# A change to a kernel

A Trainium2 kernel in raw Bass. Each change is traced through the code before it is run; then its result is given, and at the end why.

## The kernel

This version passes the check below. Parts that the changes do not touch are left out, as marked.

~~~python
from contextlib import ExitStack
import concourse.bass as bass
from concourse import mybir
F32 = mybir.dt.float32
F16 = mybir.dt.float16
I32 = mybir.dt.int32
U32 = mybir.dt.uint32
ALU = mybir.AluOpType
ACT = mybir.ActivationFunctionType
AX = mybir.AxisListType
RMAX = bass.bass_isa.ReduceOp.max
P = 128
EPS = 1e-5
EXPONENT_AT = 23
def build(nc, x, src, dst, w1l, w1r, b1, w2l, w2r, b2, router_w, ew1, eb1, ew2, eb2, out):
    N, D = x.shape
    E = src.shape[0]
# ... lines 18 to 36 stand in the diff
    MAX_TILES = (TOPK * N) // P + NE
    MIN_TILES = (TOPK * N) // P
    YS_TILES = MAX_TILES + 1
# ... lines 40 to 46 stand in the diff
        def sem(name):
            return ctx.enter_context(nc.semaphore(name))
        bank = [ctx.enter_context(nc.psum_tensor(f"bank{i}", [P, 512], F32)) for i in range(4, 8)]
        counts_ps = ctx.enter_context(nc.psum_tensor("counts_ps", [P, 4, 512], F32))
# ... lines 51 to 54 left out
        xs_dram = nc.dram_tensor("xs_dram", (NE * REGION, D), F32, kind="Internal").ap()
# ... lines 56 to 94 stand in the diff
            n = 1
            for d in shape:
                n *= d
            a = adj_flat[0:parts, used[0]:used[0] + 2 * n].bitcast(dt)
            used[0] += 2 * n
            assert used[0] <= NT * AC - AC
            return a.rearrange("p (a b) -> p a b", b=shape[1]) if len(shape) == 2 else a
        dchunk = early([CHUNK], I32, NCH)
        dchunk_f = early([CHUNK], F32, NCH)
        dnext = early([2], I32, NCH)
# ... lines 105 to 138 stand in the diff
            a = flat[:, used[0]:used[0] + 2 * n].bitcast(dt)
            used[0] += 2 * n
            if len(shape) == 2:
                a = a.rearrange("p (a b) -> p a b", b=shape[1])
            if len(shape) == 3:
                a = a.rearrange("p (a b c) -> p a b c", b=shape[1], c=shape[2])
            return a
# ... lines 146 to 163 left out
        posm = later([TOPK, NE], F32)
        slot_f = later([TOPK], F32)
# ... lines 166 to 172 stand in the diff
            assert moe_used[0] <= NT * AC
# ... lines 174 to 212 left out
        names = ["edges_in", "x_in", "w_in", "consts", "iota", "first_ge", "firsts", "chunk_ix", "chunk_in", "start_ix",
                 "run_in", "keys", "keys_tr", "keys_in", "onehot", "counted", "adj_in", "wsq", "wnorm", "wsum", "wroot",
                 "scaled", "var_in", "rstd_in", "normed", "nrm_tr", "nrm_t_in", "projected", "hi_in", "yz_in", "z_out",
# ... lines 216 to 222 stand in the diff
        y2_in = [sem(f"y2_in{c}") for c in range(NQ)]
        chain = sem("dve_chain")
        xe_in = [sem(f"xe_in{h}") for h in range(2)]
# ... lines 226 to 229 left out
        block = ctx.enter_context(nc.Block())
# ... lines 231 to 236 stand in the diff
        def _(sp):
            sp.dma_start(dchunk, chunks).then_inc(S["edges_in"], 16)
            sp.dma_start(dnext[0:NCH - 1, 0:1], chunks[1:NCH, 0:1]).then_inc(S["edges_in"], 16)
            sp.dma_start(xt[:, :], x[0:P, :]).then_inc(S["x_in"], 16)
            for to, (l, r) in ((w, (w1l, w1r)), (w2_early, (w2l, w2r))):
                sp.dma_start(to[:, :, 0:D], l.rearrange("(k p) n -> p k n", p=P)).then_inc(S["w_in"], 16)
                sp.dma_start(to[:, :, D:2 * D], r.rearrange("(k p) n -> p k n", p=P)).then_inc(S["w_in"], 16)
            for b, v in ((b1b, b1), (b2b, b2)):
                sp.dma_start(b[:, :], v.rearrange("(a n) -> a n", a=1).to_broadcast((P, D))).then_inc(S["w_in"], 16)
            with sp.Fori(0, NT - 2) as t:
# ... lines 247 to 249 left out
                sp.dma_start(tile_rows(z1_dram, t), zt[:, :]).then_inc(S["z_out"], 16)
            sp.wait_ge(S["pad_ok"], 1)
            sp.dma_start(xt[0:LAST, :], x[(NT - 1) * P:N, :]).then_inc(S["x_in"], 16)
            for t in range(NT - 2, NT):
                sp.wait_ge(S["yz_in"], t + 1)
                sp.dma_start(z1_dram[t * P:(t + 1) * P, :], zt[:, :]).then_inc(S["z_out"], 16)
# ... lines 256 to 265 stand in the diff
            sp.dma_start(w[:, :, D:2 * D], w2r.rearrange("(k p) n -> p k n", p=P)).then_inc(S["w_in"], 16)
            sp.wait_ge(S["z_out"], 16 * NT)
            sp.dma_start(zi[:, :], z1_dram[0:P, :]).then_inc(S["z_in"], 16)
            with sp.Fori(0, NT - 1) as t:
                sp.wait_ge(S["h_in"], t + 1)
                sp.dma_start(zi[:, :], tile_rows(z1_dram, t + 1)).then_inc(S["z_in"], 16)
                sp.wait_ge(S["yz_in"], t + 1 + NT)
                sp.dma_start(tile_rows(z2_dram, t), zt[:, :]).then_inc(S["y2_out"], 16)
# ... lines 274 to 317 left out
            pairs = sp.value_load(npair_i[0:1, 0:1], min_val=MIN_PAIRS, max_val=(MAX_TILES + 1) // 2)
# ... lines 319 to 345 left out
        @block.gpsimd
# ... lines 347 to 361 stand in the diff
            for k in range(NG):
# ... lines 363 to 366 left out
            with pool.Fori(0, NT) as t:
                pool.wait_ge(S["var_in"], t + 1)
                g.tensor_tensor(stat[:, 8:9], stat[:, 9:10], stat[:, 10:11], ALU.pow).then_inc(S["rstd_in"], 1)
# ... lines 370 to 381 left out
                pool.sem_inc(S["pool_held"], 1)
# ... lines 383 to 395 left out
            pairs = pool.value_load(npair_i[0:1, 0:1], min_val=MIN_PAIRS, max_val=(MAX_TILES + 1) // 2)
# ... lines 397 to 402 left out
            def gather(t, s):
                pool.wait_ge(S["gix_in"], t + 1)
                pool.sem_inc(S["pool_held"], 1)
# ... lines 406 to 409 left out
            gather(0, 0)
# ... lines 411 to 445 stand in the diff
            count = [0]
            base = [0]
            def link(ins):
                count[0] += 1
# ... lines 450 to 455 stand in the diff
            dve.wait_ge(S["edges_in"], 32)
# ... lines 457 to 470 stand in the diff
            for q, a in zip(wsq, (w[:, :, :], w2_early)):
                v.tensor_tensor(q, a, a, ALU.mult).then_inc(S["wsq"], 1)
            dve.wait_ge(S["chunk_in"], 16 * NG)
            for k in range(NG):
# ... lines 475 to 481 stand in the diff
            v.tensor_reduce(scl[:, 0:1], bank[3][:, 0:D], AX.X, ALU.max)
            v.tensor_reduce(scl[:, 1:3], bank[3][:, :].rearrange("p (s n) -> p s n", s=2), AX.X, ALU.add)
            v.tensor_reduce(scl[:, 3:4], bank[1][:, 0:D], AX.X, ALU.max)
            v.tensor_reduce(scl[:, 4:5], b1sq, AX.X, ALU.add).then_inc(S["wsum"], 1)
# ... lines 486 to 496 left out
            dve.wait_ge(S["run_in"], 32 * NG)
# ... lines 498 to 503 left out
            link(v.scalar_tensor_tensor(key_f, blk_i, float(WD), rel, ALU.mult, ALU.add))
# ... lines 505 to 517 stand in the diff
                link(v.bn_stats(stat[:, 0:6], xt[:, :]))
                dve.sem_inc(S["held"], 1)
                link(v.bn_aggr(stat[:, 6:8], stat[:, 0:6]))
                v.tensor_scalar(stat[:, 9:10], stat[:, 7:8], EPS, None, ALU.add).then_inc(S["var_in"], 1)
# ... lines 522 to 527 left out
            def split_y(t, out_, bias, scale):
                dve.wait_ge(S["hi_in"], t + 1)
                v.scalar_tensor_tensor(out_[0], bank[1][:, 0:D], scale, out_[1], ALU.mult, ALU.subtract)
                v.tensor_tensor(zt[:, :], bank[1][:, D:2 * D], bias, ALU.add).then_inc(S["yz_in"], 1)
# ... lines 532 to 534 left out
            s1 = scl_i[:, 8:9].bitcast(F32)
# ... lines 536 to 549 stand in the diff
                    dve.wait_ge(S["z_out"], 16 * t)
                split_y(t, yrow(t), b1b[:, :], s1)
            phase1(0, True)
            per = 2
            with dve.Fori(1, NT - 1) as t:
                start = count[0]
                base[0] = (t - 1) * per
# ... lines 557 to 559 left out
            count[0] += per * (NT - 3)
# ... lines 561 to 573 stand in the diff
                def then(ins, at=0):
                    n[0] += 1
                    ins.then_inc(S["all_keys"], 1)
# ... lines 577 to 583 stand in the diff
                v.tensor_copy(edge_dst, edge_i).then_inc(S["all_free"], 1)
                dve.wait_ge(S["all_in"], 32)
# ... lines 586 to 589 left out
                with dve.Fori(0, NW) as wi:
                    at, before = wi * 5, n[0]
# ... lines 592 to 599 left out
                    dve.sem_inc(S["held"], 1)
                    with dve.Fori(0, STEPS // 2) as i:
                        for q in range(2):
# ... lines 603 to 622 stand in the diff
                    dve.wait_ge(S["z_out"], 16 * NT)
# ... lines 624 to 643 stand in the diff
            link(v.tensor_scalar(base_e, iota_e, float(REGION), None, ALU.mult))
            link(v.tensor_scalar(rdeg[:, :], rdeg[:, :], i2, None, ALU.mult))
            def x2_and_norm(t, s, first=False, alone=False):
# ... lines 647 to 654 stand in the diff
                link(v.bn_stats(stat[:, 0:6], zt[:, :]))
                dve.sem_inc(S["held"], 1)
                link(v.bn_aggr(stat[:, 6:8], stat[:, 0:6]))
                v.tensor_scalar(stat[:, 9:10], stat[:, 7:8], EPS, None, ALU.add).then_inc(S["var_in"], 1)
# ... lines 659 to 670 left out
                dve.sem_inc(S["held"], 1)
# ... lines 672 to 753 left out
            v.tensor_scalar(npair_i[:, 0:1], npair_i[:, 1:2], 1, None, ALU.logical_shift_right).then_inc(S["table"], 1)
# ... lines 755 to 764 left out
            pairs = dve.value_load(npair_i[0:1, 0:1], min_val=MIN_PAIRS, max_val=(MAX_TILES + 1) // 2)
# ... lines 766 to 815 left out
        def _(pe):
            te = nc.tensor
# ... lines 818 to 825 stand in the diff
                for k in range(KD):
                    last = te.matmul(b[:, :], ones[:, :], q[:, k, :], start=(k == 0), stop=(k == KD - 1))
# ... lines 828 to 839 stand in the diff
                last.then_inc(S["nrm_tr"], 1)
            def project(t):
                pe.wait_ge(S["nrm_t_in"], t + 1)
                pe.wait_ge(S["yz_in"], t)
                for k in range(KD):
# ... lines 845 to 865 stand in the diff
                                last = te.matmul(bank[1][:, :], nrm_t[:, k * P:(k + 1) * P], w[:, k, :],
                                                 start=(k == 0), stop=(k == KD - 1))
                            last.then_inc(S["projected"], 1)
# ... lines 869 to 920 stand in the diff
            project(2 * NT - 1)
            def route(t, s, step, rows=P):
                if step == 0:
                    pe.wait_ge(S["normed"], t + 1 + NT)
                    pe.wait_ge(S["nrm_t_in"], t + 2 * NT)
                    for k in range(KD):
                        last = te.transpose(bank[0][:, k * P:(k + 1) * P], tok[s][:, k * P:(k + 1) * P], ident[:, :])
                    last.then_inc(S["nrm_tr"], 1)
                if step == 1:
                    pe.wait_ge(S["nrm_t_in"], t + 1 + 2 * NT)
                    for k in range(KD):
                        last = te.matmul(bank[1][:, 0:NE], nrm_t[:, k * P:(k + 1) * P], rw_t[:, k, :],
                                         start=(k == 0), stop=(k == KD - 1))
                    last.then_inc(S["logits"], 1)
                if step == 2:
                    pe.wait_ge(S["masks"], t + 1)
                    te.matmul(bank[3][:, 0:NE], tri[0:rows, :], both[0:rows, :], start=True, stop=True)
                    te.matmul(bank[3][:, NE:2 * NE], ones[0:rows, :], both[0:rows, :], start=True, stop=True
                              ).then_inc(S["prefix"], 1)
# ... lines 940 to 956 stand in the diff
            pe.wait_ge(S["rw_in"], 16 * KD)
            pe.wait_ge(S["iota"], 6)
# ... lines 959 to 972 left out
            pairs = pe.value_load(npair_i[0:1, 0:1], min_val=MIN_PAIRS, max_val=(MAX_TILES + 1) // 2)
# ... lines 974 to 998 left out
        def _(act):
            a = nc.scalar
# ... lines 1001 to 1006 stand in the diff
                a.activation(nrm_t[:, :], bank[0][:, 0:D], func).then_inc(S["nrm_t_in"], 1)
# ... lines 1008 to 1031 stand in the diff
                with act.Fori(0, NW) as wi:
# ... lines 1033 to 1036 left out
                act.wait_ge(S["all_kept"], NW + 1)
                act.sem_inc(S["all_done"], 1)
            def phase2(t, first=False):
                turn(t + NT, ACT.Relu)
                if not first:
                    act.wait_ge(S["y2_out"], 32 * t)
                high(t + NT, yo[:, D:2 * D], scl_i[:, 9:10].bitcast(F32))
# ... lines 1044 to 1046 left out
            def phase3(t):
                act.wait_ge(S["nrm_tr"], t + 1 + 2 * NT)
# ... lines 1049 to 1055 stand in the diff
            pairs = act.value_load(npair_i[0:1, 0:1], min_val=MIN_PAIRS, max_val=(MAX_TILES + 1) // 2)
            def turn_rows():
                for h in range(2):
                    a.activation(xe_t[h], counts_ps[:, h, 0:D], ACT.Copy).then_inc(S["xe_t_in"], 1)
            act.wait_ge(S["xe_tr"], 1)
# ... lines 1061 to 1088 left out
~~~

## The check

Each version is built for the chip and then run in the instruction-level simulator with its race detector on. The run must end, and the outputs must be finite and agree with the reference within bounds. A version can fail by a data race, a semaphore race, a deadlock, NaN or inf, wrong values, a read of memory that it has not written, or a refusal by the build. The simulator fills memory that was never written with NaN and refuses most reads of bytes that still belong to an earlier tile. The race detector takes semaphore waits and drains, with what follows from them, as order. Queue order serves between TensorE's matmuls and transposes, except in the row-tile case below; on another engine it does not order a compute instruction's write after an earlier compute instruction's read, whatever the distance. It also counts as data races, when nothing orders them, two engines on one PSUM bank and 32-partition quadrant, reads included; two matmuls from different row tiles of one tiling mode into one bank and quadrant; and two Pool instructions in which different Q7 cores both read or both write the same 16 partitions, the cores being counted from each operand's start partition. A wait on an engine's compute instruction covers its earlier compute instructions. Most reads of SBUF or PSUM bytes last written under another tensor's name are refused, padding included.

## Change 1, to the kernel above

~~~diff
--- before.py
+++ after.py
@@ -18,19 +18,22 @@
     KD = D // P
     NT = -(-N // P)
     LAST = N - (NT - 1) * P
-    WD = 12
+    WD = 4
     KEYS = NT * WD
-    WPG = 88
-    NG = 3
-    NW = NG * WPG
-    NPAIR = NW // 2
-    RUN = 250
-    JE = RUN // 2
-    PAIRS_PER_TILE = 4
-    CHUNK = 400
+    GW = 8
+    HALF = 4
+    TILE_GROUPS = P // (GW * WD)
+    NW = -(-N // (GW * WD)) * GW
+    NGROUP = NW // GW
+    WPP = 112
+    NG = NW // WPP
+    RUN = 125
+    FIRSTS = 4
+    CHUNK = FIRSTS * RUN
     NCH = E // CHUNK
+    ALL_COLS = 400
+    ALL_ROWS = E // ALL_COLS
     AC = NT * P
-    YW = 2 * D + 2
     NE = router_w.shape[0]
     TOPK = 2
     REGION = N + P + (-(N + P)) % 16
@@ -40,7 +43,8 @@
     SPARE = YS_TILES - MIN_TILES
     MIN_PAIRS = (TOPK * N) // P // 2
     NTAB = MAX_TILES + 5
-    assert NCH <= P and NCH * CHUNK == E and NW * WD >= N and KEYS <= 512 and NW * WD <= AC
+    assert NCH <= P and NCH * CHUNK == E and ALL_ROWS <= P and ALL_ROWS * ALL_COLS == E
+    assert NW == NG * WPP and N <= NW * WD <= AC and KEYS <= P and GW == 2 * HALF and HALF * P == 512
     with ExitStack() as ctx:
         def sb(name, shape, dt):
             return ctx.enter_context(nc.sbuf_tensor(name, shape, dt))
@@ -56,39 +60,45 @@
         ys_dram = nc.dram_tensor("ys_dram", ((YS_TILES + SPARE) * P, D), F32, kind="Internal").ap()
         ys_rows = ys_dram[0:YS_TILES * P, :]
         adj = sb("adj", [P, NT, AC], F16)
-        y = sb("y", [P, NT, YW], F16)
+        y = sb("y", [P, NT, 2 * D], F16)
         w = sb("w", [P, KD, 2 * D], F32)
         b1b = sb("b1b", [P, D], F32)
         b2b = sb("b2b", [P, D], F32)
         ident = sb("ident", [P, P], F32)
         ones = sb("ones", [P, P], F32)
-        iota_h = sb("iota_h", [P, KEYS], F16)
-        oh_src = sb("oh_src", [P, 2, 4, P], F16)
-        oh_key = sb("oh_key", [P, 2, 4, KEYS], F16)
-        key_t = sb("key_t", [P, 2, NW], F32)
-        lo_t = sb("lo_t", [P, 2, NW], F32)
+        one_h = sb("one_h", [P, 1], F16)
+        iota_4 = sb("iota_4", [P, P, HALF], F16)
+        onehots = sb("onehots", [P, 2 * GW * (P + KEYS)], F16)
+        oh_src = onehots[:, 0:2 * GW * P].rearrange("p (s c) -> p s c", s=2)
+        oh_key = onehots[:, 2 * GW * P:].rearrange("p (s c) -> p s c", s=2)
+        key_t = sb("key_t", [P, 2 * ALL_COLS], F16)
+        lo_t = sb("lo_t", [P, 2 * ALL_COLS], F16)
         rows = sb("rows", [P, 4 * D], F32)
         xt, nrm, nrm_t, zi = (rows[:, k * D:(k + 1) * D] for k in range(4))
         zt = sb("zt", [P, D], F32)
         yo = sb("yo", [P, 2 * D], F16)
         stat = sb("stat", [P, 16], F32)
         rdeg = sb("rdeg", [P, NT], F32)
+        rdeg1 = sb("rdeg1", [P, NT], F32)
         scl = sb("scl", [P, 16], F32)
         scl_i = sb("scl_i", [P, 16], I32)
-        flag = sb("flag", [P, 8], F32)
-        flag_all = sb("flag_all", [P, 8], F32)
+        flag = sb("flag", [P, 16], F32)
+        flag_all = sb("flag_all", [P, 16], F32)
         flag_i = sb("flag_i", [P, 2], I32)
-        edge_i = rows[0:NCH, 0:CHUNK].bitcast(I32)
-        edge_lo = rows[0:NCH, 2 * D:2 * D + CHUNK]
-        edge_dst = key_t[0:NCH, :, :].rearrange("p a b -> p (a b)")[:, 0:CHUNK]
-        edge_blk = lo_t[0:NCH, :, :].rearrange("p a b -> p (a b)")[:, 0:CHUNK]
+        edge_i = rows[0:ALL_ROWS, 0:ALL_COLS].bitcast(I32)
+        edge_lo = rows[0:ALL_ROWS, 2 * D:2 * D + ALL_COLS]
+        edge_dst = key_t[0:ALL_ROWS, :].bitcast(F32)
+        edge_blk = lo_t[0:ALL_ROWS, :].bitcast(F32)
         w_flat = w[:, :, :].rearrange("p k n -> p (k n)")
-        edge_key = w_flat[0:NCH, 0:CHUNK]
-        edge_rel = w_flat[0:NCH, CHUNK:2 * CHUNK]
-        zero_h = yo[0:NCH, 0:P]
-        window_at = stat[0:NCH, 15:16]
+        edge_key = w_flat[0:ALL_ROWS, 0:ALL_COLS]
+        edge_rel = w_flat[0:ALL_ROWS, ALL_COLS:2 * ALL_COLS]
+        zero_h = yo[0:ALL_ROWS, 0:P]
+        window_at = stat[0:ALL_ROWS, 15:16]
         STEP = 4
-        STEPS = CHUNK // STEP
+        STEPS = ALL_COLS // STEP
+        all_src = oh_src[0:ALL_ROWS, :, 0:STEP * P].rearrange("p s (c k) -> p s c k", c=STEP)
+        all_key = oh_key[0:ALL_ROWS, :, 0:STEP * KEYS].rearrange("p s (c k) -> p s c k", c=STEP)
+        all_iota = iota_4[0:ALL_ROWS, :, 0:1].rearrange("p k a -> p (k a)")
         used = [0]
         adj_flat = adj[:, :, :].rearrange("p b c -> p (b c)")
         def early(shape, dt, parts=P):
@@ -105,34 +115,34 @@
         dnext_f = early([2], F32, NCH)
         falls = early([CHUNK], F32, NCH)
         wstart = early([NW], I32, NCH)
-        below = early([NW], F32, NCH)
-        wlo_i = early([4], I32, WPG)
-        wlo = early([4], F32, WPG)
-        row_f = early([NG], F32, WPG)
-        row_u = early([NG], U32, WPG)
-        crow = early([NG, CHUNK], I32, WPG)
-        cless = early([NG, CHUNK], F32, WPG)
-        start_f = early([NG], F32, WPG)
-        start_u = early([NG], U32, WPG)
-        cnt_f = early([NG], F32, WPG)
-        run_d = early([NG, RUN], I32, WPG)
-        run_s = early([NG, RUN], I32, WPG)
-        rel = early([NG, RUN], F32, WPG)
-        valid = early([NG, RUN], F32, WPG)
-        inside = early([NG, RUN], F32, WPG)
-        blk_i = early([NG, RUN], I32, WPG)
-        lo_i = early([NG, RUN], I32, WPG)
-        key_f = early([NG, RUN], F32, WPG)
-        key1 = early([NG, RUN], F32, WPG)
-        lo1 = early([NG, RUN], F32, WPG)
-        last_in = early([NG], F32, WPG)
-        not_end = early([NG], F32, WPG)
+        below = early([FIRSTS, NW], F32, NCH)
+        wlo_i = early([NG], I32, WPP)
+        wlo = early([NG], F32, WPP)
+        row_f = early([NG], F32, WPP)
+        row_u = early([NG], U32, WPP)
+        crow = early([NG, RUN], I32, WPP)
+        cless = early([NG, RUN], F32, WPP)
+        start_f = early([NG], F32, WPP)
+        start_u = early([NG], U32, WPP)
+        cnt_f = early([NG], F32, WPP)
+        run_d = early([NG, RUN], I32, WPP)
+        run_s = early([NG, RUN], I32, WPP)
+        rel = early([NG, RUN], F32, WPP)
+        valid = early([NG, RUN], F32, WPP)
+        inside = early([NG, RUN], F32, WPP)
+        blk_i = early([NG, RUN], I32, WPP)
+        lo_i = early([NG, RUN], I32, WPP)
+        key_f = early([NG, RUN], F32, WPP)
+        key1 = early([NG, RUN], F32, WPP)
+        lo1 = early([NG, RUN], F32, WPP)
+        last_in = early([NG], F32, WPP)
+        not_end = early([NG], F32, WPP)
+        deg_eq = early([NT * P // WD, WD], F16, RUN)
         b1sq = early([D], F32)
         w2_early = early([KD, 2 * D], F32)
         wsq = [early([KD, 2 * D], F32) for _ in range(2)]
-        oh_flat = oh_key[:, :, :, :].rearrange("p a b c -> p (a b c)")
         oh_used = [0]
-        def later(shape, dt, flat=oh_flat, used=oh_used):
+        def later(shape, dt, flat=onehots, used=oh_used):
             n = 1
             for d in shape:
                 n *= d
@@ -166,7 +176,7 @@
         slot_u = [later([TOPK], U32) for _ in range(2)]
         coef = later([NT, TOPK], F32)
         slots = later([NT, TOPK], U32)
-        assert oh_used[0] <= 2 * 4 * KEYS
+        assert oh_used[0] <= 2 * GW * (P + KEYS)
         moe_used = [0]
         def expert(shape, dt):
             a = later(shape, dt, adj_flat, moe_used)
@@ -216,7 +226,7 @@
                  "agg", "z_in", "h_in", "y2_out", "x2_in", "out_sem", "pad_ok", "flag_in", "flag_all",
                  "tri_in", "rw_in", "u_ready", "u_out", "logits", "top", "expd", "masks", "prefix", "slots", "scattered",
                  "flag_out", "all_in", "all_free", "all_keys", "all_onehot", "all_counted", "all_open", "all_window", "all_kept",
-                 "all_done", "held", "pool_held", "table", "padded", "zeros", "ew_in", "xe_in", "xe_tr", "xe_t_in", "hid", "hb_in", "ge_in", "ge_tr",
+                 "all_done", "deg_eq", "deg_counted", "pe_step", "held", "pool_held", "table", "padded", "zeros", "ew_in", "xe_in", "xe_tr", "xe_t_in", "hid", "hb_in", "ge_in", "ge_tr",
                  "ge_t_in", "ye_ps", "ye_in", "ye_out", "gix_in", "yg_in", "ug_in", "og_in", "og_out"]
         S = {n: sem(n) for n in names}
         NQ = 5
@@ -231,6 +241,7 @@
         runs_src = src[0:E].rearrange("(p c) -> p c", c=RUN)
         runs_dst = dst[0:E].rearrange("(p c) -> p c", c=RUN)
         chunks = dst.rearrange("(p c) -> p c", c=CHUNK)
+        runs_of_dst = dst.rearrange("(p c) -> p c", c=RUN)
         def tile_rows(ap, t):
             return ap[bass.ds(t * P, P), :]
         @block.sync
@@ -256,10 +267,10 @@
             sp.wait_ge(S["flag_out"], 1)
             with sp.If(sp.value_load(flag_i[0:1, 0:1], min_val=0, max_val=1) == 1):
                 sp.wait_ge(S["projected"], NT)
-                sp.wait_ge(S["adj_in"], NPAIR)
-                sp.dma_start(edge_i, chunks).then_inc(S["all_in"], 16)
+                sp.wait_ge(S["adj_in"], NGROUP)
+                sp.dma_start(edge_i, dst.rearrange("(p c) -> p c", c=ALL_COLS)).then_inc(S["all_in"], 16)
                 sp.wait_ge(S["all_free"], 1)
-                sp.dma_start(edge_i, src.rearrange("(p c) -> p c", c=CHUNK)).then_inc(S["all_in"], 16)
+                sp.dma_start(edge_i, src.rearrange("(p c) -> p c", c=ALL_COLS)).then_inc(S["all_in"], 16)
                 sp.wait_ge(S["all_done"], 1)
             sp.wait_ge(S["projected"], NT)
             sp.dma_start(w[:, :, 0:D], w2l.rearrange("(k p) n -> p k n", p=P)).then_inc(S["w_in"], 16)
@@ -347,15 +358,15 @@
         def _(pool):
             g = nc.gpsimd
             g.iota(wstart, [[WD, NW]], base=0, channel_multiplier=0).then_inc(S["iota"], 1)
-            g.iota(wlo_i[:, 0:NG], [[WD * WPG, NG]], base=0, channel_multiplier=WD).then_inc(S["iota"], 1)
-            g.iota(iota_h[:, :], [[1, KEYS]], base=1, channel_multiplier=0,
+            g.iota(wlo_i, [[WD * WPP, NG]], base=0, channel_multiplier=WD).then_inc(S["iota"], 1)
+            g.iota(iota_4[:, :, :], [[1, P], [0, HALF]], base=1, channel_multiplier=0,
                    allow_small_or_imprecise_dtypes=True).then_inc(S["iota"], 1)
             pool.wait_ge(S["consts"], 1)
             g.affine_select(out=ident[:, :], in_=ident[:, :], compare_op=ALU.not_equal, fill=1.0, base=0,
                             pattern=[[-1, P]], channel_multiplier=1).then_inc(S["iota"], 1)
             pool.wait_ge(S["chunk_ix"], 1)
             for k in range(NG):
-                g.indirect_dma_start(crow[:, k, :], None, chunks,
+                g.indirect_dma_start(crow[:, k, :], None, runs_of_dst,
                                      bass.IndirectOffsetOnAxis(ap=row_u[:, k:k + 1], axis=0)
                                      ).then_inc(S["chunk_in"], 16)
             pool.wait_ge(S["start_ix"], 1)
@@ -411,35 +422,35 @@
             with pool.Fori(0, NT // RING) as i:
                 for q in range(RING):
                     gather(i * RING + (q + 1), (q + 1) % RING)
-        def pair_onehots(dve, pair, slot):
-            dve.wait_ge(S["counted"], pair * 2 - 2)
-            pair_onehots_now(pair, slot)
-        def pair_onehots_now(pair, slot):
-            for h in range(2):
-                for j in range(2):
-                    w = pair * 2 + h
-                    nc.vector.tensor_scalar(oh_src[0:JE, slot, 2 * h + j, :], iota_h[0:JE, 0:P],
-                                            lo_t[0:JE, j, bass.ds(w, 1)], None, ALU.is_equal)
-                    last = nc.vector.tensor_scalar(oh_key[0:JE, slot, 2 * h + j, :], iota_h[0:JE, :],
-                                                   key_t[0:JE, j, bass.ds(w, 1)], None, ALU.is_equal)
-                last.then_inc(S["onehot"], 1)
-        def pair_counts(pe, pair, slot):
-            for h in range(2):
-                pe.wait_ge(S["onehot"], pair * 2 + h + 1)
-                for j in range(2):
-                    last = nc.tensor.matmul(counts_ps[:, 2 * slot + h, 0:KEYS], oh_src[0:JE, slot, 2 * h + j, :],
-                                            oh_key[0:JE, slot, 2 * h + j, :], start=(j == 0), stop=(j == 1))
-                last.then_inc(S["counted"], 1)
-        def pair_keep(act, pair, slot):
-            act.wait_ge(S["counted"], pair * 2 + 2)
+        def group_onehots(dve, group, slot):
+            dve.wait_ge(S["counted"], group - 1)
+            group_onehots_now(group, slot)
+        def group_onehots_now(group, slot):
+            for oh, n, of in ((oh_src, P, lo_t), (oh_key, KEYS, key_t)):
+                last = nc.vector.tensor_tensor(
+                    oh[0:RUN, slot, :].rearrange("p (g k w) -> p g k w", g=2, w=HALF),
+                    iota_4[0:RUN, 0:n, :].rearrange("p (g k) w -> p g k w", g=1).to_broadcast((RUN, 2, n, HALF)),
+                    of[0:RUN, bass.ds(group * GW, GW)].rearrange("p (g a w) -> p g a w", g=2, a=1
+                                                                 ).to_broadcast((RUN, 2, n, HALF)), ALU.is_equal)
+            last.then_inc(S["onehot"], 1)
+        def group_counts(pe, group, slot):
+            pe.wait_ge(S["onehot"], group + 1)
+            for g in range(2):
+                stat_g = oh_src[0:RUN, slot, g * HALF * P:(g + 1) * HALF * P].rearrange("p (k w) -> p k w", w=HALF)
+                mov_g = oh_key[0:RUN, slot, g * HALF * KEYS:(g + 1) * HALF * KEYS].rearrange("p (k w) -> p k w", w=HALF)
+                for h in range(HALF):
+                    last = nc.tensor.matmul(counts_ps[:, 2 * slot + g, h * P:h * P + KEYS],
+                                            stat_g[:, :, h:h + 1].rearrange("p k a -> p (k a)"),
+                                            mov_g[:, :, h:h + 1].rearrange("p k a -> p (k a)"), start=True, stop=True)
+            last.then_inc(S["counted"], 1)
+        def group_keep(act, group, slot):
+            act.wait_ge(S["counted"], group + 1)
             nc.scalar.activation(
-                adj[:, :, bass.ds(pair * 2 * WD, 2 * WD)].rearrange("p b (h d) -> p b h d", h=2),
-                counts_ps[:, 2 * slot:2 * slot + 2, 0:KEYS].rearrange("p h (b d) -> p b h d", d=WD),
+                adj[:, :, bass.ds(group * GW * WD, GW * WD)].rearrange("p b (h d) -> p b h d", d=WD),
+                counts_ps[:, 2 * slot:2 * slot + 2, :].rearrange("p g (w c) -> p (g w) c", w=HALF)[:, :, 0:KEYS]
+                .rearrange("p h (b d) -> p b h d", d=WD),
                 ACT.Copy).then_inc(S["adj_in"], 1)
-        PER3 = 32
-        FIRST_TAIL = NT * PAIRS_PER_TILE
-        TAIL = (NPAIR - FIRST_TAIL) // 2
-        assert NPAIR == FIRST_TAIL + 2 * TAIL
+        PER3 = 34
         @block.vector
         def _(dve):
             v = nc.vector
@@ -450,6 +461,7 @@
                 ins.then_inc(chain, 1)
                 dve.wait_ge(chain, base[0] + count[0])
             v.memset(ident[:, :], 0.0).then_inc(S["consts"], 1)
+            v.memset(one_h[:, :], 1.0)
             v.memset(ones[:, :], 1.0).then_inc(S["consts"], 1)
             v.memset(stat[:, 10:11], -0.5)
             v.memset(flag[:, :], 0.0)
@@ -457,14 +469,16 @@
             v.tensor_copy(dchunk_f, dchunk)
             link(v.tensor_copy(dnext_f[0:NCH - 1, 0:1], dnext[0:NCH - 1, 0:1]))
             dve.wait_ge(S["iota"], 3)
-            v.tensor_scalar(below, wstart, dchunk_f[:, 0:1], None, ALU.is_gt).then_inc(S["first_ge"], 1)
-            v.tensor_copy(wlo[:, 0:NG], wlo_i[:, 0:NG])
+            for j in range(FIRSTS):
+                last = v.tensor_scalar(below[:, j, :], wstart, dchunk_f[:, j * RUN:j * RUN + 1], None, ALU.is_gt)
+            last.then_inc(S["first_ge"], 1)
+            v.tensor_copy(wlo, wlo_i)
             v.tensor_tensor(flag[0:NCH - 1, 1:2], dchunk_f[0:NCH - 1, CHUNK - 1:CHUNK], dnext_f[0:NCH - 1, 0:1],
                             ALU.is_gt)
             link(v.tensor_tensor(falls[:, 0:CHUNK - 1], dchunk_f[:, 0:CHUNK - 1], dchunk_f[:, 1:CHUNK], ALU.is_gt))
             v.tensor_reduce(flag[0:NCH, 0:1], falls[:, 0:CHUNK - 1], AX.X, ALU.max)
             dve.wait_ge(S["firsts"], 1)
-            link(v.tensor_scalar(row_f, bank[2][0:WPG, 0:NG], -1.0, 0.0, ALU.add, ALU.max))
+            link(v.tensor_scalar(row_f, bank[2][0:WPP, 0:NG], -1.0, 0.0, ALU.add, ALU.max))
             v.tensor_copy(row_u, row_f).then_inc(S["chunk_ix"], 1)
             dve.wait_ge(S["w_in"], 96)
             v.tensor_tensor(b1sq, b1b[:, :], b1b[:, :], ALU.mult)
@@ -475,7 +489,7 @@
                 ins = v.tensor_scalar(cless[:, k, :], crow[:, k, :], wlo[:, k:k + 1], None, ALU.is_lt)
             link(ins)
             link(v.tensor_reduce(cnt_f, cless, AX.X, ALU.add))
-            link(v.scalar_tensor_tensor(start_f, row_f, float(CHUNK), cnt_f, ALU.mult, ALU.add))
+            link(v.scalar_tensor_tensor(start_f, row_f, float(RUN), cnt_f, ALU.mult, ALU.add))
             link(v.tensor_scalar(start_f, start_f, float(E - RUN), None, ALU.min))
             v.tensor_copy(start_u, start_f).then_inc(S["start_ix"], 1)
             dve.wait_ge(S["wnorm"], 2)
@@ -505,13 +519,23 @@
             link(v.scalar_tensor_tensor(valid, rel, float(WD), inside, ALU.is_lt, ALU.mult))
             v.scalar_tensor_tensor(key1, key_f, 1.0, valid, ALU.add, ALU.mult).then_inc(S["keys"], 1)
             link(v.tensor_scalar(not_end, start_f, float(E - RUN), None, ALU.is_lt))
-            v.scalar_tensor_tensor(flag[0:WPG, 2:2 + NG], rel[:, :, RUN - 1:RUN].rearrange("p g a -> p (g a)"), float(WD),
+            v.scalar_tensor_tensor(flag[0:WPP, 2:2 + NG], rel[:, :, RUN - 1:RUN].rearrange("p g a -> p (g a)"), float(WD),
                                    not_end, ALU.is_lt, ALU.mult).then_inc(S["flag_in"], 1)
-            v.memset(y[:, :, 2 * D:2 * D + 1], 1.0)
+            dve.wait_ge(S["flag_in"], 1)
             dve.wait_ge(S["keys_tr"], 1)
             v.memset(adj[:, :, NW * WD:AC], 0.0)
-            v.tensor_copy(key_t[0:JE, :, :], counts_ps[0:JE, 0:2, 0:NW])
-            link(v.tensor_copy(lo_t[0:JE, :, :], counts_ps[0:JE, 2:4, 0:NW]))
+            v.memset(deg_eq[:, NW:, :], 0.0)
+            for b in range(2):
+                for d in range(WD):
+                    last = v.tensor_scalar(deg_eq[:, HALF * WPP * b:min(HALF * WPP * (b + 1), NW), d:d + 1]
+                                           .rearrange("p w a -> p (w a)"),
+                                           bank[b][0:RUN, 0:min(HALF, NG - HALF * b) * WPP], float(d), None, ALU.is_equal)
+            last.then_inc(S["deg_eq"], 1)
+            for b in range(2):
+                m = min(HALF, NG - HALF * b) * WPP
+                v.tensor_copy(key_t[0:RUN, HALF * WPP * b:HALF * WPP * b + m], counts_ps[0:RUN, b, 0:m])
+                last = v.tensor_copy(lo_t[0:RUN, HALF * WPP * b:HALF * WPP * b + m], counts_ps[0:RUN, 2 + b, 0:m])
+            link(last)
             v.memset(stat[:, 11:12], 0.0).then_inc(S["scaled"], 1)
             def stats(t):
                 dve.wait_ge(S["x_in"], 16 * (t + 1))
@@ -536,14 +560,14 @@
             s2 = scl_i[:, 9:10].bitcast(F32)
             i1 = scl_i[:, 10:11].bitcast(F32)
             i2 = scl_i[:, 11:12].bitcast(F32)
-            def phase1(t, first=False, pairs=PAIRS_PER_TILE):
+            def phase1(t, first=False, groups=TILE_GROUPS):
                 stats(t)
-                for q in range(pairs):
-                    pair = t * PAIRS_PER_TILE + q
+                for q in range(groups):
+                    group = t * TILE_GROUPS + q
                     if first and q < 2:
-                        pair_onehots_now(pair, q % 2)
+                        group_onehots_now(group, q % 2)
                     else:
-                        pair_onehots(dve, pair, q % 2)
+                        group_onehots(dve, group, q % 2)
                     if q == 0:
                         normalise(t, not first)
                 if not first:
@@ -561,13 +585,10 @@
             dve.wait_ge(S["nrm_tr"], NT - 1)
             link(v.memset(xt[:, :], 0.0))
             v.memset(stat[:, 11:12], 0.0).then_inc(S["pad_ok"], 1)
-            phase1(NT - 1)
-            with dve.Fori(0, TAIL) as i:
-                for q in range(2):
-                    pair_onehots(dve, i * 2 + (FIRST_TAIL + q), q)
+            phase1(NT - 1, groups=NGROUP - (NT - 1) * TILE_GROUPS)
             dve.wait_ge(S["flag_all"], 1)
-            link(v.tensor_reduce(flag_all[:, 5:6], flag_all[:, 0:5], AX.X, ALU.max))
-            v.tensor_copy(flag_i[:, 0:1], flag_all[:, 5:6]).then_inc(S["flag_out"], 1)
+            link(v.tensor_reduce(flag_all[:, 15:16], flag_all[:, 0:2 + NG], AX.X, ALU.max))
+            v.tensor_copy(flag_i[:, 0:1], flag_all[:, 15:16]).then_inc(S["flag_out"], 1)
             dve.wait_ge(S["flag_out"], 1)
             with dve.If(dve.value_load(flag_i[0:1, 0:1], min_val=0, max_val=1) == 1):
                 n = [0]
@@ -577,7 +598,7 @@
                     dve.wait_ge(S["all_keys"], at + n[0])
                 dve.wait_ge(S["projected"], NT)
                 dve.wait_ge(S["z_out"], 16 * NT)
-                dve.wait_ge(S["counted"], NW)
+                dve.wait_ge(S["counted"], NGROUP)
                 dve.wait_ge(S["all_in"], 16)
                 then(v.memset(zero_h, 0.0))
                 then(v.memset(window_at, 0.0))
@@ -603,20 +624,23 @@
                             dve.wait_ge(S["all_counted"], wi * STEPS + i * 2 + (q + 1))
                             for c in range(STEP):
                                 col = (i * 2 + q) * STEP + c
-                                v.tensor_scalar(oh_src[0:NCH, q, c, :], iota_h[0:NCH, 0:P],
+                                v.tensor_scalar(all_src[:, q, c, :], all_iota,
                                                 edge_lo[:, bass.ds(col, 1)], None, ALU.is_equal)
-                                last = v.tensor_scalar(oh_key[0:NCH, q, c, :], iota_h[0:NCH, :],
+                                last = v.tensor_scalar(all_key[:, q, c, :], all_iota[:, 0:KEYS],
                                                        edge_key[:, bass.ds(col, 1)], None, ALU.is_equal)
                             last.then_inc(S["all_onehot"], 1)
-            def phase2(t, first=False):
+                dve.wait_ge(S["deg_counted"], 2)
+            dve.wait_ge(S["deg_counted"], 1)
+            link(v.tensor_scalar(rdeg1[:, :], bank[2][:, 0:NT], 1.0, None, ALU.max))
+            link(v.reciprocal(rdeg[:, :], rdeg1[:, :]))
+            link(v.tensor_scalar(rdeg1[:, :], rdeg[:, :], i1, None, ALU.mult))
+            def phase2(t, s):
                 dve.wait_ge(S["agg"], t + 1)
-                link(v.tensor_scalar(stat[:, 9:10], counts_ps[:, 0, D:D + 1], 1.0, None, ALU.max))
-                link(v.reciprocal(stat[:, 8:9], stat[:, 9:10]))
-                v.tensor_copy(rdeg[:, bass.ds(t, 1)], stat[:, 8:9])
-                link(v.tensor_tensor(stat[:, 11:12], stat[:, 8:9], i1, ALU.mult))
                 dve.wait_ge(S["z_in"], 16 * (t + 1))
+                d = rdeg1[:, bass.ds(t, 1)]
+                link(v.scalar_tensor_tensor(zi[:, :], counts_ps[:, s, 0:D], d, zi[:, :], ALU.mult, ALU.add))
                 dve.wait_ge(S["nrm_tr"], t + NT)
-                v.scalar_tensor_tensor(nrm[:, :], counts_ps[:, 0, 0:D], stat[:, 11:12], zi[:, :], ALU.mult, ALU.add
+                v.scalar_tensor_tensor(nrm[:, :], counts_ps[:, s, D:2 * D], d, zi[:, :], ALU.mult, ALU.add
                                        ).then_inc(S["h_in"], 1)
             def phase2_split(t, first=False):
                 if first:
@@ -624,20 +648,23 @@
                 else:
                     dve.wait_ge(S["y2_out"], 32 * t)
                 split_y(t + NT, (yo[:, 0:D], yo[:, D:2 * D]), b2b[:, :], s2)
-            phase2(0)
-            phase2(1)
+            phase2(0, 0)
+            phase2(1, 1)
             phase2_split(0, True)
-            per = 3
-            with dve.Fori(2, NT) as t:
+            phase2(2, 0)
+            phase2_split(1)
+            per = 2
+            with dve.Fori(1, NT // 2) as i:
                 start = count[0]
-                base[0] = (t - 2) * per
-                phase2(t)
-                phase2_split(t - 1)
+                base[0] = (i - 1) * per
+                for q in range(2):
+                    phase2(i * 2 + (q + 1), (q + 1) % 2)
+                    phase2_split(i * 2 + q)
                 assert count[0] - start == per
             base[0] = 0
-            count[0] += per * (NT - 3)
+            count[0] += per * (NT // 2 - 2)
             phase2_split(NT - 1)
-            dve.wait_ge(S["counted"], NW)
+            dve.wait_ge(S["counted"], NGROUP)
             v.memset(tri, 1.0).then_inc(S["tri_in"], 1)
             dve.wait_ge(S["iota"], 5)
             link(v.tensor_copy(iota_e, iota_ei))
@@ -647,8 +674,10 @@
                 dve.wait_ge(S["agg"], t + 1 + NT)
                 dve.wait_ge(S["z_in"], 16 * (t + 1 + NT))
                 dve.wait_ge(S["x_in"], 16 * (t + 1 + NT))
-                link(v.scalar_tensor_tensor(zt[:, :], counts_ps[:, s, 0:D], rdeg[:, bass.ds(t, 1)], zi[:, :],
-                                            ALU.mult, ALU.add))
+                for half in range(2):
+                    link(v.scalar_tensor_tensor(zt[:, :], counts_ps[:, s, half * D:(half + 1) * D],
+                                                rdeg[:, bass.ds(t, 1)], zt[:, :] if half else zi[:, :],
+                                                ALU.mult, ALU.add))
                 last = v.tensor_tensor(zt[:, :], zt[:, :], xt[:, :], ALU.add)
                 last.then_inc(S["x2_in"], 1)
                 dve.wait_ge(S["x2_in"], t + 1)
@@ -818,8 +847,9 @@
             pe.wait_ge(S["consts"], 2)
             pe.wait_ge(S["first_ge"], 1)
             for k in range(NG):
-                last = te.matmul(bank[2][0:WPG, k:k + 1], below[:, k * WPG:(k + 1) * WPG], ones[0:NCH, 0:1],
-                                 start=True, stop=True)
+                for j in range(FIRSTS):
+                    last = te.matmul(bank[2][0:WPP, k:k + 1], below[:, j, k * WPP:(k + 1) * WPP], ones[0:NCH, 0:1],
+                                     start=(j == 0), stop=(j == FIRSTS - 1))
             last.then_inc(S["firsts"], 1)
             pe.wait_ge(S["wsq"], 2)
             for q, b in zip(wsq, (bank[3], bank[1])):
@@ -828,12 +858,19 @@
                 last.then_inc(S["wnorm"], 1)
             pe.wait_ge(S["keys"], 1)
             pe.wait_ge(S["iota"], 4)
-            for k in range(NG):
-                for j in range(2):
-                    for n, a in ((j, key1), (2 + j, lo1)):
-                        last = te.transpose(counts_ps[0:JE, n, k * WPG:(k + 1) * WPG], a[:, k, j * JE:(j + 1) * JE],
-                                            ident[0:WPG, 0:WPG])
+            pe.wait_ge(S["wsum"], 1)
+            for to, a in ((bank, rel), ((counts_ps[:, 0], counts_ps[:, 1]), key1),
+                          ((counts_ps[:, 2], counts_ps[:, 3]), lo1)):
+                for k in range(NG):
+                    last = te.transpose(to[k // HALF][0:RUN, k % HALF * WPP:(k % HALF + 1) * WPP], a[:, k, :],
+                                        ident[0:WPP, 0:WPP])
             last.then_inc(S["keys_tr"], 1)
+            pe.wait_ge(S["deg_eq"], 1)
+            for t in range(NT):
+                last = te.matmul(bank[2][:, t:t + 1],
+                                 deg_eq[:, t * P // WD:(t + 1) * P // WD, :].rearrange("p w d -> p (w d)"),
+                                 one_h[0:RUN, :], start=True, stop=True)
+            last.then_inc(S["deg_counted"], 1)
             def transposes(t):
                 for k in range(KD):
                     last = te.transpose(bank[0][:, k * P:(k + 1) * P], nrm[:, k * P:(k + 1) * P], ident[:, :])
@@ -845,21 +882,21 @@
                     last = te.matmul(bank[1][:, :], nrm_t[:, k * P:(k + 1) * P], w[:, k, :],
                                      start=(k == 0), stop=(k == KD - 1))
                 last.then_inc(S["projected"], 1)
-            def counts(pair, slot, fresh):
+            def counts(group, slot, fresh):
                 if fresh:
                     pe.wait_ge(S["scaled"], 1)
                 else:
-                    pe.wait_ge(S["adj_in"], pair - 1)
-                pair_counts(pe, pair, slot)
-            def phase1(t, first=False):
-                for q in range(PAIRS_PER_TILE):
-                    counts(t * PAIRS_PER_TILE + q, q % 2, first and q < 2)
+                    pe.wait_ge(S["adj_in"], group - 1)
+                group_counts(pe, group, slot)
+            def phase1(t, first=False, groups=TILE_GROUPS):
+                for q in range(groups):
+                    counts(t * TILE_GROUPS + q, q % 2, first and q < 2)
                     if q == 1:
                         pe.wait_ge(S["normed"], t + 1)
                         if not first:
                             pe.wait_ge(S["nrm_t_in"], t)
                         transposes(t)
-                    if q == 2:
+                    if q == min(2, groups - 1):
                         if first:
                             pe.wait_ge(S["nrm_t_in"], 1)
                             for k in range(KD):
@@ -869,52 +906,64 @@
                         else:
                             project(t)
             phase1(0, True)
-            with pe.Fori(1, NT) as t:
+            with pe.Fori(1, NT - 1) as t:
                 phase1(t)
-            with pe.Fori(0, TAIL) as i:
-                for q in range(2):
-                    counts(i * 2 + (FIRST_TAIL + q), q, False)
-            def aggregate(t, mid, cols):
+            phase1(NT - 1, groups=NGROUP - (NT - 1) * TILE_GROUPS)
+            def aggregate(t, s, mid=None, at=NT // 3, mid2=None, ready=None):
                 for b in range(NT):
-                    if mid is not None and b == NT // 3:
+                    if ready is not None:
+                        ready(b)
+                    if mid is not None and b == at:
                         mid()
-                    a = adj[:, b, bass.ds(t * P, P)]
-                    te.matmul(counts_ps[:, 0, 0:cols], a, y[:, b, D:D + cols], start=(b == 0), stop=False)
-                    last = te.matmul(counts_ps[:, 0, 0:D], a, y[:, b, 0:D], start=False, stop=(b == NT - 1))
+                    if mid2 is not None and b == NT // 4 * 3:
+                        mid2()
+                    last = te.matmul(counts_ps[:, s, :], adj[:, b, bass.ds(t * P, P)], y[:, b, :],
+                                     start=(b == 0), stop=(b == NT - 1))
                 last.then_inc(S["agg"], 1)
-            def phase2(t, first=False):
-                if not first:
+            def phase2(t, s, fresh=False, first=False):
+                if not fresh:
+                    pe.wait_ge(S["h_in"], t - 1)
+                def mid():
                     pe.wait_ge(S["h_in"], t)
-                def mid():
                     pe.wait_ge(S["nrm_t_in"], t + NT - 1)
                     transposes(t + NT - 1)
-                aggregate(t, None if first else mid, D + 1)
+                aggregate(t, s, None if first else mid)
                 if not first:
                     project(t + NT - 1)
             pe.wait_ge(S["flag_out"], 1)
             with pe.If(pe.value_load(flag_i[0:1, 0:1], min_val=0, max_val=1) == 1):
-                pe.wait_ge(S["adj_in"], NPAIR)
+                pe.wait_ge(S["adj_in"], NGROUP)
                 pe.sem_inc(S["all_counted"], 2)
                 with pe.Fori(0, NW) as wi:
                     pe.wait_ge(S["all_kept"], wi + 1)
                     pe.wait_ge(S["all_onehot"], wi * STEPS + 1)
-                    te.matmul(counts_ps[:, 0, 0:KEYS], zero_h, iota_h[0:NCH, :], start=True, stop=False)
+                    te.matmul(counts_ps[:, 0, 0:KEYS], zero_h, all_iota[:, 0:KEYS], start=True, stop=False)
                     with pe.Fori(0, STEPS // 2) as i:
                         for q in range(2):
                             pe.wait_ge(S["all_onehot"], wi * STEPS + i * 2 + (q + 1))
                             for c in range(STEP):
-                                last = te.matmul(counts_ps[:, 0, 0:KEYS], oh_src[0:NCH, q, c, :],
-                                                 oh_key[0:NCH, q, c, :], start=False, stop=False)
+                                last = te.matmul(counts_ps[:, 0, 0:KEYS], all_src[:, q, c, :],
+                                                 all_key[:, q, c, :], start=False, stop=False)
                             last.then_inc(S["all_counted"], 1)
-                    te.matmul(counts_ps[:, 0, 0:KEYS], zero_h, iota_h[0:NCH, :], start=False, stop=True
+                    te.matmul(counts_ps[:, 0, 0:KEYS], zero_h, all_iota[:, 0:KEYS], start=False, stop=True
                               ).then_inc(S["all_window"], 1)
                 pe.wait_ge(S["all_kept"], NW + 1)
+                with pe.Fori(0, NT) as t:
+                    for b in range(NT):
+                        last = te.matmul(bank[2][:, bass.ds(t, 1)], adj[:, b, bass.ds(t * P, P)], one_h[:, :],
+                                         start=(b == 0), stop=(b == NT - 1))
+                    pe.sem_inc(S["pe_step"], 1)
+                pe.wait_ge(S["pe_step"], NT)
+                pe.sem_inc(S["deg_counted"], 1)
             pe.wait_ge(S["w_in"], 128)
-            pe.wait_ge(S["adj_in"], NPAIR)
+            pe.wait_ge(S["adj_in"], NGROUP)
             pe.wait_ge(S["yz_in"], NT)
-            phase2(0, True)
-            with pe.Fori(1, NT) as t:
-                phase2(t)
+            phase2(0, 0, True, True)
+            phase2(1, 1, True)
+            phase2(2, 0)
+            with pe.Fori(1, NT // 2) as i:
+                for q in range(2):
+                    phase2(i * 2 + (q + 1), (q + 1) % 2)
             pe.wait_ge(S["h_in"], NT)
             pe.wait_ge(S["nrm_t_in"], 2 * NT - 1)
             transposes(2 * NT - 1)
@@ -940,17 +989,11 @@
             def phase3(t, s, first=False, route_last=True):
                 if not first:
                     pe.wait_ge(S["x2_in"], t - 1)
-                for b in range(NT):
-                    if first and b % (NT // NQ) == 0:
-                        pe.wait_ge(y2_in[b // (NT // NQ)], 16)
-                    if route_last and b == NT // 2:
-                        route(t - 1, 1 - s, 0)
-                    if route_last and b == NT // 4 * 3:
-                        route(t - 1, 1 - s, 1)
-                    a = adj[:, b, bass.ds(t * P, P)]
-                    te.matmul(counts_ps[:, s, 0:D], a, y[:, b, D:2 * D], start=(b == 0), stop=False)
-                    last = te.matmul(counts_ps[:, s, 0:D], a, y[:, b, 0:D], start=False, stop=(b == NT - 1))
-                last.then_inc(S["agg"], 1)
+                aggregate(t, s,
+                          (lambda: route(t - 1, 1 - s, 0)) if route_last else None, NT // 2,
+                          (lambda: route(t - 1, 1 - s, 1)) if route_last else None,
+                          (lambda b: pe.wait_ge(y2_in[b // (NT // NQ)], 16) if b % (NT // NQ) == 0 else None
+                           ) if first else None)
                 if route_last:
                     route(t - 1, 1 - s, 2)
             phase3(0, 0, True, False)
@@ -1001,6 +1044,7 @@
             act.wait_ge(S["wsum"], 1)
             a.activation(scl[:, 8:13], scl[:, 0:5], ACT.Sqrt).then_inc(S["wroot"], 1)
             act.wait_ge(S["scaled"], 1)
+            act.wait_ge(S["deg_counted"], 1)
             def turn(t, func):
                 act.wait_ge(S["nrm_tr"], t + 1)
                 act.wait_ge(S["projected"], t)
@@ -1008,24 +1052,22 @@
             def high(t, to, scale):
                 act.wait_ge(S["projected"], t + 1)
                 a.activation(to, bank[1][:, 0:D], ACT.Copy, scale=scale).then_inc(S["hi_in"], 1)
-            def phase1(t, first=False):
-                for q in range(PAIRS_PER_TILE):
-                    pair_keep(act, t * PAIRS_PER_TILE + q, q % 2)
+            def phase1(t, first=False, groups=TILE_GROUPS):
+                for q in range(groups):
+                    group_keep(act, t * TILE_GROUPS + q, q % 2)
                     if q == 1:
                         if first:
                             act.wait_ge(S["nrm_tr"], 1)
                             a.activation(nrm_t[:, :], bank[0][:, 0:D], ACT.Copy).then_inc(S["nrm_t_in"], 1)
                         else:
                             turn(t, ACT.Copy)
-                    if q == 2:
+                    if q == min(2, groups - 1):
                         high(t, y[:, bass.ds(t, 1), D:2 * D].rearrange("p a n -> p (a n)"),
                              scl_i[:, 8:9].bitcast(F32))
             phase1(0, True)
-            with act.Fori(1, NT) as t:
+            with act.Fori(1, NT - 1) as t:
                 phase1(t)
-            with act.Fori(0, TAIL) as i:
-                for q in range(2):
-                    pair_keep(act, i * 2 + (FIRST_TAIL + q), q)
+            phase1(NT - 1, groups=NGROUP - (NT - 1) * TILE_GROUPS)
             act.wait_ge(S["flag_out"], 1)
             with act.If(act.value_load(flag_i[0:1, 0:1], min_val=0, max_val=1) == 1):
                 act.sem_inc(S["all_kept"], 1)
@@ -1049,7 +1091,7 @@
                 a.activation(nrm_t[:, :], bank[0][:, 0:D], ACT.Copy).then_inc(S["nrm_t_in"], 1)
                 act.wait_ge(S["top"], t + 1)
                 a.activation(ex, mx, ACT.Exp, bias=neg, accum_out=esum[:, 0:1]).then_inc(S["expd"], 1)
-            act.wait_ge(S["counted"], NW)
+            act.wait_ge(S["counted"], NGROUP)
             with act.Fori(0, NT) as t:
                 phase3(t)
             act.wait_ge(S["table"], 1)
~~~

### Trace

1. The diff in order.
   - Constants: WD 12→4, groups of GW=8 windows, WPP=112, RUN=125, CHUNK=500, ALL_COLS=400.
   - SBUF: `y` loses its ones column; `one_h`, `iota_4`, `onehots`, `rdeg1` are new; `key_t`/`lo_t` become F16; `flag` widens to 16.
   - Early arrays: `below`, `wlo`, `deg_eq`.
   - Semaphores `deg_eq`, `deg_counted`, `pe_step`.
   - SP: flag path. Pool: iotas, gather from `runs_of_dst`.
   - Helpers `group_onehots`, `group_counts`, `group_keep`.
   - DVE: firsts, keys, `deg_eq`, phase 1, fallback, phase 2, x2.
   - PE: firsts, transposes, degree matmuls, phases 1 to 3.
   - ACT: `deg_counted` wait, phase 1, `counted` wait.

2. Sizes. NT is not printed as a number. `KEYS = NT*WD <= P` gives NT ≤ 32. `range(1, NT // 2)` with q in 0, 1, after tiles 0, 1, 2, reaches t = 2(NT/2−1)+2 = NT, out of range for even NT; for odd NT it ends at NT−1. So NT is odd. y2_in has NQ=5 with `NT // NQ`, so NT=25 is consistent. The old `assert` NW*WD=264*12=3168 ≥ N with AC=3200 fits NT=25, N in 3073..3168. Then TILE_GROUPS=128/32=4, NW=ceil(N/32)*8. WPP=112 must divide NW: N in 3105..3136 gives NW=784=7*112, NG=7, NGROUP=98. KEYS=100. NW*WD=3136 ≤ 3200. The old tail agrees: 132 pairs = 100+2*16. E divisible by 400, 500 and 125 is asserted.

3. D and banks. `bank[3][:, :]` split s=2 beside `0:D` gives 2D=512, D=256. The aggregate now writes `counts_ps[:, s, :]`, 512 fp32, one bank, with moving `y[:, b, :]` of 2D=512. This is legal.

4. Flag. `flag[0:WPP, 2:2+NG]` is columns 2..8 and `flag_all[:, 0:2+NG]` is 0..8, result column 15. The left-out Pool lines reduce `flag` to `flag_all`; a width written there is unseen. The diff leaves that line alone, so either it takes the whole tensors or it is written through shapes. Old width was 8, with 5 used; a `[:, :]` form covers 16. Nothing printed contradicts it.

5. First windows. `below[:, j, :]` compares each window start with the first dst of run 4p+j. PE sums over j with start at j=0, stop at j=3, into `bank[2][0:112, k]`, k 0..6. Each group closes before the next starts in the bank, so clearing bits loses nothing. `row_f` is count−1 clamped. `crow` is [112,7,125] I32, gathered from `runs_of_dst` rows of 125. Consistent. `wlo_i` is now written by `g.iota(wlo_i, [[448, 7]])` with channel multiplier 4: window k*112+p starts at 4*(k*112+p). Correct. `wstart` [784] step 4 is correct.

6. Early space. Bytes per partition, limit NT*AC−AC = 76,800 halves = 153,600 bytes. dchunk 2000, dchunk_f 2000, dnext 8+8, falls 2000, wstart 3136, below 4*784*4=12544, wlo_i+wlo 56, row_f, row_u 56; crow, cless 7000; start_f, start_u, cnt_f 84; run_d, run_s, rel, valid, inside, blk_i, lo_i, key_f, key1, lo1 at 3500 each = 35000; last_in, not_end 56. `deg_eq` F16 [800,4]: 6400 bytes of data, but `early` charges 2*n halves = 12800 bytes. Here `adj_flat[.., used:used+2n].bitcast(dt)` with F16 gives 2n = 6400 elements, and the rearrange `"p (a b) -> p a b", b=4` would give a = 1600, not 800. So `deg_eq` is [125, 1600, 4]; is that harmful?

7. Follow it. `v.memset(deg_eq[:, NW:, :], 0.0)` clears rows 784..1599: a superset of the needed 784..799, all inside its own 12,800 bytes. Writers use 0:784, and matmul t reads rows 32t..32t+31, at most 799. Harmless. b1sq 1024; w2_early is KD=2 × 512 × 4 = 4096, wsq 8192. Sum: 6016+3136+12544+56+56+7000+84+35000+56+12800+13312 ≈ 90,060, below 153,600.

8. Overlap of early data with adj. `v.memset(adj[:, :, NW*WD:AC], 0.0)` writes columns 3136..3199 of every block b; block 0 in bytes 6272..6399, which lies inside early arrays (`wstart`/`below` around 6016..21,696). Blocks up to 14 touch early arrays. Is `deg_eq` hit? It sits at about 63,948..76,748; block stride is 6400, so stripes at 6400b+6272: b=9 gives 63,872..63,999, b=10 70,272..70,399, b=11 76,672..76,799. The memset is DVE and precedes the `deg_eq` writes in program order, so the zeros in adj columns 3136..3199 of b=10 are overwritten by `deg_eq` values.

9. Does that leave garbage in adj? Rows 0..124 of adj[:, 10, 3136:3200] then hold `deg_eq` bytes 70,272−63,948=6324 onward: row 790 upward, elements 3162..3225. Rows 784..1599 are zeroed by the second memset, and 784*4=3136 elements precede it. So b=10 holds zeros. b=9's stripe 63,872..63,999 covers the first 51 bytes or so of `deg_eq`: rows 0..6, nonzero 0/1 flags written after the memset. The later group_keep writes only columns 0..3135, so these stale one-hots stay in columns 3136+.

10. Are those columns read? Tile 24 aggregates adj columns 3072..3199; outputs 3136..3199 are padding destinations. LAST = N−3072 ≤ 64. Values are finite 0 or 1, so padded dst rows get a finite extra. Source side: y rows of padding are stationary partitions, unaffected. Padding rows of h2 and x2 are not stored as outputs (N rows only), and route takes a `rows` parameter. In layer 2, the source partitions of block 24 beyond N have adj key 0, since no src reaches them. Finite, and not stored as outputs.

11. Same-engine order there. The adj memset at b=9 and the `deg_eq` tensor_scalar writes to overlapping bytes are both DVE writes with no link between them. Does the detector ask order for write after write? A DVE data dependence of the same queue through waits and drains only: "queue order serves between TensorE's matmuls and transposes"; "on another engine it does not order a write after an earlier read". Write after write is not named there. The `deg_eq[:, NW:, :]` memset and the adj memset overlap likewise at b=10 and 11. Old code: adj memset stripes hit early arrays read earlier by DVE, PE or DMA. The added `dve.wait_ge(S["flag_in"], 1)` before the memset closes DVE's own reads (rel, not_end), and keys_tr closes PE's reads of key1, lo1, rel. The author plainly considered these hazards.

12. Group zero of phase 1 versus `deg_eq`. ACT's group_keep overwrites adj, hence `deg_eq`, which PE reads. ACT waits `deg_counted` ≥1, on the last matmul. Closed. bank[2] degree results stay until `rdeg1` is read. bank[0] and bank[1] hold transposed rel, read by DVE under `deg_eq`; PE next writes bank[0] in `transposes(0)` after `normed`, well later. PE waits `wsum` before writing bank[1], whose norms DVE read. Closed. b=0 reads bank[0] 0:448, b=1 bank[1] 0:336; HALF*WPP=448, fits 512.

13. Degrees. `deg_eq[r, w, d]` is rel==d over the 125-edge run of window w. Rel outside 0..3 matches nothing. Overlap from clamped starts: rel is absolute to the window, so edges before it are negative. Column order w*4+d is dst. Sums land on partition = dst in tile, column t. `rel` precision is fp32. A stop=True matmul with F16 operands is fine. Bank[2] is not touched in phase 1 by printed lines.

14. One-hots. `iota_4[p, k, w]` = k+1. F16 compares with key_t F16: keys ≤ 100, lo ≤ 128 exact. Output layout g, k, w: 2*128*4=1024=GW*P. oh_key 2*100*4=800. `group_counts` places window h at bank offset h*128, 100 columns, bank 2*slot+g. Separate starts in one bank are each closed. `group_keep` reads p (g w)=8, 0:100 → b h d: matches adj view. Columns of each written range only, no unwritten reads.

15. Waits. DVE needs counted ≥ group−1: group 2 reuses slot 0, needs group 0 done, count 1. PE waits adj_in ≥ group−1, likewise. Last tile: NGROUP−96=2 groups; q==1 both transposes and, as min(2,1)=1, project, in the same trip; ACT turns then highs. DVE normalises at q=0. No cycle: ACT keep 97 needs PE counted 98, issued before transposes.

16. First-trip `key_t` link: `link(last)` waits its completion, covering earlier DVE ones. The slices: b=1 covers 448..783. `key_t` has 800 columns. Bank view `counts_ps[0:RUN, b, 0:m]` is written by the transposes. PE then overwrites counts_ps only after `scaled`. Closed.

17. Phase 2. PE alternates slots 0, 1 and waits h_in ≥ t−1: DVE done with tile t−2. DVE: first link ends, the second reads slot and increments h_in. ACT's `nrm` reuse guarded by nrm_tr. zi is rewritten in place, then SP reloads after h_in ≥ t+1. `per=2` with two q: phase2 holds one link each, so two. Base (i−1)*2; total trips 11 for NT=25, count added 2 in trace plus 2*(12−2)=20, total 22. Correct. Tile counts: i=11 gives t=23, 24. Correct. phase2_split(23) is last inside, then 24. PE's `mid` waits h_in ≥ t, needing DVE tile t−1, which needs agg t; fine. Tile 1: fresh, mid waits h_in≥1. Good.

18. Phase 3. x2_and_norm has one extra link per call; its loop constant is PER3 32→34: two calls per loop trip, one added link each (one before, two now). Two extra per trip agrees. `later` region: onehots 2*8*228=3648 halves; old oh_key was 2*4*300=2400. It reuses oh_src too, after `counted` ≥ NGROUP. The `x2_and_norm` second link reads and writes zt, after the first's wait. Closed.

19. Fallback. `deg_counted` first wait 1, then 2 inside If, both DVE, in order; increments are both PE. The pe_step `sem_inc` is sequencer-only: it need not follow matmul completion, and the Trainium skill warns exactly of that for a PE nop. If the branch is not taken, as runs of ≤125 edges suggest, this is not executed. `i1` rescale follows.

20. Weighing. Every count resolves; the riskiest access is the overlap of the adj padding stripe with `deg_eq`, two DVE writes, closed for PE by `deg_eq` and for ACT by `deg_counted`, with only finite padding left over. The fallback increment is a weakness if that branch is tested. The forecast is a pass.

Verdict before the run: it passes the check (chance of passing: 62 in 100).

### Result

The version failed with a data race.

~~~text
RaceCondition: Single-core race (core 0)
WRITE(adj) without proper synchronization with prior op WRITE(adj) which is DVE instruction #61, but this WRITE is only synchronized with DVE instructions through #60.
Prior Instruction I-837 : DVE Memset wait:S[keys_tr]>=1 out=[dt.uint32@adj_set+1568:[[40000, 128], [1600, 25], [1, 32]]] mode=Const constant=0 
Current Instruction I-838 : DVE Memset out=[dt.uint32@adj_set+17555:[[40000, 125], [1, 1632]]] mode=Const constant=0 
~~~

## Trying a fix

Step 11 names this pair, unlinked: I-837 is the `adj` stripe memset (#61), I-838 the `deg_eq[:, NW:, :]` memset. Words 17555 to 19186 meet stripes 17568 to 17599 and 19168 to 19199. Completion must precede every `deg_eq` write; `link` also covers the block 9 overlap.

~~~diff
--- before.py
+++ after.py
@@ -524,5 +524,5 @@
             dve.wait_ge(S["flag_in"], 1)
             dve.wait_ge(S["keys_tr"], 1)
-            v.memset(adj[:, :, NW * WD:AC], 0.0)
+            link(v.memset(adj[:, :, NW * WD:AC], 0.0))
             v.memset(deg_eq[:, NW:, :], 0.0)
             for b in range(2):
~~~

The chain wait completes the stripe memset before the first `deg_eq` write; the later `deg_eq` writes are disjoint. The link precedes every loop, so `count[0]` carries its extra increment and each `per` stays valid. Block 9 keeps finite flags only in padding columns. What may still show is the `pe_step` increment, which is not attached to a matmul, if the fallback runs, or a flag width in left-out lines. A pass is likelier. Chance of passing: 70 in 100.

The patched version passed the check.

The run confirms that waiting for the stripe memset before the `deg_eq` writes satisfies the check; the patched version was not run on a chip. The patch cures the fault for the check. "Completion must precede every `deg_eq` write" is too wide: only the writes that share words with a stripe need it. The pass does not clear the fallback, with its `pe_step` increment.

## Why change 1 failed

The check takes semaphore waits and drains as order, and its queue-order allowance is for TensorE. Two DVE writes to the same bytes therefore need a completion wait or a drain between them.

The original kernel had the same memset line, over its own padding columns, but the DVE writes printed directly after it went to `key_t` and `lo_t`, outside `adj`, so no wait was needed there. Both reported memsets write zero, so either order leaves the same bytes on a chip.

On a chip. Only the checker objects to this; by the code and the pages no harm to the result on a chip follows (not run).

The trace in hindsight. Step 11 went wrong. It had the overlaps and asked "Does the detector ask order for write after write?", then left the question open because write after write "is not named there". The check names what counts as order, and DVE queue order is not in it. The `flag_in` and `keys_tr` waits that the step cited precede both memsets and order neither against the other.

Step 20 repeated this, calling the pair "closed" by `deg_eq` and `deg_counted`, which order PE and ACT, not DVE's two writes.

Smaller slips: step 8's "Blocks up to 14" should be 13, since block 14's stripe starts at byte 95,872, past 90,060. Step 10 calls the rows of `y` stationary, but in `aggregate` the `adj` slice is the stationary operand and `y` the moving one, as step 3 says. Step 17 gives the reuse of `nrm` to ACT, but DVE writes `nrm` and it is DVE that waits on `nrm_tr`. Step 19 reverses DVE's two waits: the wait for 2, inside the `If`, comes before the wait for 1. None of these bears on the failure.

Step 19's weakness, `pe.sem_inc(S["pe_step"], 1)` not following matmul completion, stands unchanged in the patched version.

To carry over. When two DVE writes go to views of one tensor, such as a scratch array and padding strips, compute the byte overlap. Where they share bytes, this check requires a completion wait or a drain between them, even when they are adjacent and both write zero.
